# A change to a kernel

A Trainium2 kernel in raw Bass for eight cores. Each change is traced through the code before it is run; then its result is given, and at the end why.

## The inputs

From the reference program:

~~~python
kernel_name = 'mk_seq_postln_d1_jaxref_1024_aa1f2e'
def setup_inputs(seed: int = 0):
    np.random.seed(seed)
    _w = jnp.asarray
    def _L0_attn_setup():
        import jax, jax.numpy as jnp
        import numpy as np
        B, T, D = (8, 2048, 1024)
        K_SIZE = 1024
        key = jax.random.key(seed)
        ks = jax.random.split(key, 4)
        s = 0.02
        return {'minibatch': jax.random.normal(ks[0], (B, T, D), dtype=jnp.float32), 'Wq': jax.random.normal(ks[1], (D, K_SIZE), dtype=jnp.float32) * s, 'bq': jnp.zeros((K_SIZE,), dtype=jnp.float32), 'Wk': jax.random.normal(ks[2], (D, K_SIZE), dtype=jnp.float32) * s, 'bk': jnp.zeros((K_SIZE,), dtype=jnp.float32), 'Wv': jax.random.normal(ks[3], (D, D), dtype=jnp.float32) * s, 'bv': jnp.zeros((D,), dtype=jnp.float32)}
    _L0_attn_in = _L0_attn_setup()
    def _L0_ffn_setup():
        import jax, jax.numpy as jnp
        import numpy as np
        D_MODEL = 1024
        M = 64
        INNER = 16
        key = jax.random.key(seed)
        ks = jax.random.split(key, 9)
        def init(k, shape, fan_in):
            bound = 1.0 / np.sqrt(fan_in)
            return jax.random.uniform(k, shape, jnp.float32, -bound, bound)
        x = jax.random.normal(ks[0], (16, 4096, D_MODEL), dtype=jnp.float32)
        Win = init(ks[1], (D_MODEL, M), D_MODEL)
        bin_ = init(ks[2], (M,), D_MODEL)
        W1 = init(ks[3], (M, INNER), 1)
        b1 = init(ks[4], (M, INNER), 1)
        W2 = init(ks[5], (M, INNER), INNER)
        b2 = init(ks[6], (M,), INNER)
        Wout = init(ks[7], (M, D_MODEL), M)
        bout = init(ks[8], (D_MODEL,), M)
        return {'x': x, 'Win': Win, 'bin_': bin_, 'W1': W1, 'b1': b1, 'W2': W2, 'b2': b2, 'Wout': Wout, 'bout': bout}
    _L0_ffn_in = _L0_ffn_setup()
    _d = {
        "L0_attn_minibatch": _L0_attn_in["minibatch"],
        "L0_attn_Wq": _L0_attn_in["Wq"],
        "L0_attn_bq": _L0_attn_in["bq"],
        "L0_attn_Wk": _L0_attn_in["Wk"],
        "L0_attn_bk": _L0_attn_in["bk"],
        "L0_attn_Wv": _L0_attn_in["Wv"],
        "L0_attn_bv": _L0_attn_in["bv"],
        "L0_ffn_Win": _L0_ffn_in["Win"],
        "L0_ffn_bin_": _L0_ffn_in["bin_"],
        "L0_ffn_W1": _L0_ffn_in["W1"],
        "L0_ffn_b1": _L0_ffn_in["b1"],
        "L0_ffn_W2": _L0_ffn_in["W2"],
        "L0_ffn_b2": _L0_ffn_in["b2"],
        "L0_ffn_Wout": _L0_ffn_in["Wout"],
        "L0_ffn_bout": _L0_ffn_in["bout"],
    }
    _x0 = _d["L0_attn_minibatch"]
    _d["L0_attn_minibatch"] = jax.random.normal(jax.random.fold_in(jax.random.key(seed), 1), (8, 2048, 1024), dtype=_x0.dtype)
    del _x0
    return _d
~~~

## The kernel

This version passes the check below. Parts that the changes do not touch are left out, as marked.

~~~python
import numpy as np
import concourse.bass as bass
import concourse.mybir as mybir
from concourse.bass_utils import run_bass_kernel_spmd
from contextlib import ExitStack
F32 = mybir.dt.float32
BF16 = mybir.dt.bfloat16
AF = mybir.ActivationFunctionType
ALU = mybir.AluOpType
AX = mybir.AxisListType
T, D = 2048, 1024
NT, NDC = 16, 8
M, INNER = 64, 16
NXS = 8
VS = D + M
CW = [T - 128 * jc for jc in range(NT)]
COFF = [sum(CW[:jc]) for jc in range(NT)]
PTOT = sum(CW)
NCH = [2 if w > 1024 else 1 for w in CW]
CH0 = [sum(NCH[:jc]) for jc in range(NT)]
LATE = 12
TQ = {12: 0, 13: 0, 14: 0, 15: 2, 16: 5}
NRA = 5
BANK6, BANK7 = 6 * 512, 7 * 512
def chunk(jc, c):
    return COFF[jc] + 1024 * c, min(1024, CW[jc] - 1024 * c)
def big_slots():
    slot, n = {}, 0
    for s in range(LATE):
        for c in range(NCH[s]):
            slot["s", s, c] = n % 3
# ... lines 32 to 40 left out
    slot["o", 9] = slot["k", 15]
    for s in range(LATE, NT + 1):
        if s < NT:
            slot["s", s, 0] = 2
        slot["r", s - 1] = s % 2
        slot["o", s - 2] = 2
    slot["o", 15] = 1
    return slot
SLOT = big_slots()
BASE = [0, 1024, 2048]
def build_nc(debug=False):
    nc = bass.Bass("TRN2", target_bir_lowering=False)
    def din(name, shape):
        return nc.dram_tensor(name, shape, F32, kind="ExternalInput").ap()
# ... lines 55 to 72 left out
    z_h = nc.dram_tensor("z", [T, D], F32, kind="ExternalOutput").ap()
    left, right, sems = ExitStack(), ExitStack(), ExitStack()
    def sbl(name, shape, dtype):
        return left.enter_context(nc.sbuf_tensor(name + "_sb", shape, dtype, side="left"))
    def sem(name):
        return sems.enter_context(nc.semaphore(name))
    ps = left.enter_context(nc.psum_tensor("ps", [128, 4096], F32))
    xT = sbl("xT", [128, NDC * T], BF16)
    Kp = sbl("Kp", [128, NDC * T], BF16)
    V = sbl("V", [128, NT * VS], BF16)
    P = sbl("P", [128, PTOT], BF16)
    B = sbl("B", [128, NDC * D], BF16)
# ... lines 85 to 90 left out
    WU = sbl("WU", [128, NDC * 65], BF16)
# ... lines 92 to 104 left out
    c_s = sbl("c_s", [128, 16], F32)
    eps = sbl("eps", [128, 1], F32)
    nm0 = sbl("nm0", [128, 16], F32)
    nm1 = sbl("nm1", [128, 16], F32)
# ... lines 109 to 115 left out
    ysum = sbl("ysum", [128, 32], F32)
    nmean = sbl("nmean", [128, 32], F32)
    ssq = sbl("ssq", [128, 32], F32)
    lnv = sbl("lnv", [128, 32], F32)
    rstd = sbl("rstd", [128, 32], F32)
    sb2 = sbl("sb2", [128, 2 * 128], BF16)
    gTs = sbl("gTs", [M + 1, 2 * 128], BF16)
    r1 = ExitStack()
    wv = r1.enter_context(nc.sbuf_tensor("wv_sb", [128, NDC * D], BF16, side="right"))
    wkT = r1.enter_context(nc.sbuf_tensor("wkT_sb", [128, NDC * D], BF16, side="right"))
    wqT = r1.enter_context(nc.sbuf_tensor("wqT_sb", [128, NDC * D], BF16, side="right"))
# ... lines 127 to 135 left out
    bvrh = B[M:M + 1, 4096:5120]
    sWv = [[sem(f"sWv{vt}_{k}") for k in range(8)] for vt in range(2)]
    sX0 = [sem(f"sX0_{k}") for k in range(8)]
    sX1 = [sem(f"sX1_{k}") for k in range(8)]
    sX2 = [sem(f"sX2_{k}") for k in range(4)]
    sX3 = [sem(f"sX3_{k}") for k in range(4)]
    sBv, sWvT, aX1 = sem("sBv"), sem("sWvT"), sem("aX1")
    sWk = [sem(f"sWk{k}") for k in range(8)]
    sWq = [sem(f"sWq{k}") for k in range(8)]
    sCst, sFfn, sFb, sWin, sZst = sem("sCst"), sem("sFfn"), sem("sFb"), sem("sWin"), sem("sZst")
    sXs = [sem(f"sXs{k}") for k in range(NXS)]
    pV, pCs, pB, pW, pU, pK, pVw = (sem("pV"), sem("pCs"), sem("pB"), sem("pW"), sem("pU"),
                                    sem("pK"), sem("pVw"))
    pS, pSp, pR, pT, pG, pO = sem("pS"), sem("pSp"), sem("pR"), sem("pT"), sem("pG"), sem("pO")
    vX0, vV, vRep, vWc, vWu, vU, vVw, vSet, vOne = (
        sem("vX0"), sem("vV"), sem("vRep"), sem("vWc"), sem("vWu"), sem("vU"), sem("vVw"),
        sem("vSet"), sem("vOne"))
    vB1, vH, pB2 = sem("vB1"), sem("vH"), sem("pB2")
    vMax, vMin, vEb, vSum, vRc, vR0, vSc = (sem("vMax"), sem("vMin"), sem("vEb"), sem("vSum"),
                                            sem("vRc"), sem("vR0"), sem("vSc"))
    vY, vNm, vS, vG, vZp, vNm2, vZ = (sem("vY"), sem("vNm"), sem("vS"), sem("vG"), sem("vZp"),
                                      sem("vNm2"), sem("vZ"))
    aWv, aB, aK, aEx, aF0, aSq, aLn, aRs, aH, aSq2, aLn2, aRs2 = (
        sem("aWv"), sem("aB"), sem("aK"), sem("aEx"), sem("aF0"), sem("aSq"), sem("aLn"),
        sem("aRs"), sem("aH"), sem("aSq2"), sem("aLn2"), sem("aRs2"))
    pRh, pOh, vBn, vMv = sem("pRh"), sem("pOh"), sem("vBn"), sem("vMv")
    vRh, vZh, aNb, aZ = sem("vRh"), sem("vZh"), sem("aNb"), sem("aZ")
    vBr, pBv, aBv = sem("vBr"), sem("pBv"), sem("aBv")
    emptied = {}
    def pair(k):
        return ps[:, k * 1024:(k + 1) * 1024]
    csum = ps[:, BANK7:BANK7 + 64]
    bvwp = ps[:, BANK6 + 64:BANK6 + 128]
    wp, up, qkp = BANK6 + 128, BANK6 + 136, BANK6 + 144
    VWP = (1024, 1024 + 512, BANK6 + 256)
    BP = (0, 1, 2, 3, 0, 1, 2, 0)
    KP = (0, 1, 2, 0)
    VWT = ((0, 7), (7, 7), (14, 2))
    with nc.Block() as block:
        xT3 = xT[:, :].rearrange("p (c t) -> p c t", c=NDC)
        xt4 = xt_h.rearrange("b c p t -> b p c t")
        V3 = V[:, :].rearrange("p (t v) -> p t v", t=NT)
        WU3 = WU[:, :].rearrange("p (c m) -> p c m", c=NDC)
        @block.gpsimd
        def _(g):
            g.wait_ge(sX1[2], 16)
            for b, sXb in ((2, sX2), (3, sX3)):
                for k in range(4):
                    g.dma_start(out=xT3[:, 2 * k:2 * k + 2, b * 512:b * 512 + 512],
                                in_=xt4[b, :, 2 * k:2 * k + 2, :]).then_inc(sXb[k], 16)
            g.dma_start(out=bqkv[:, :], in_=bqkv_h).then_inc(sCst, 16)
            for kc in range(NDC):
                g.dma_start(out=wkT[:, kc * D:(kc + 1) * D],
                            in_=wkT_h[kc * 128:(kc + 1) * 128, :]).then_inc(sWk[kc], 16)
                g.dma_start(out=wqT[:, kc * D:(kc + 1) * D],
                            in_=wqT_h[kc * 128:(kc + 1) * 128, :]).then_inc(sWq[kc], 16)
            g.wait_ge(aX1, 8)
            g.dma_start(out=wvT.rearrange("p (c o) -> p c o", c=NDC),
                        in_=wvT_h.rearrange("(c p) o -> p c o", p=128)).then_inc(sWvT, 16)
            g.dma_start(out=mask[:, :], in_=mask_h).then_inc(sFfn, 16)
            g.dma_start(out=ident[:, :], in_=ident_h).then_inc(sFfn, 16)
            g.dma_start(out=wout[0:M, :], in_=wout_h).then_inc(sFfn, 16)
            g.dma_start(out=wout[M:M + 1, :], in_=boutr_h).then_inc(sFfn, 16)
        @block.tensor
        def _(t):
            def vmm(tt, vt, kc, k):
                return t.matmul(ps[:, k * 1024 + vt * 512:k * 1024 + vt * 512 + 512],
                                xT[:, kc * T + tt * 128:kc * T + tt * 128 + 128],
                                wv[:, kc * D + vt * 512:kc * D + vt * 512 + 512],
                                start=(kc == 0), stop=(kc == 7))
# ... lines 206 to 212 left out
            def vpass(b, vt):
                for kc in range(NDC):
                    landed(b, vt, kc)
                    for i in range(4):
                        if kc == 0 and b == 0 and i == 3:
                            t.wait_ge(aBv, 1)
                        if kc == 0 and b >= 1:
                            t.wait_ge(vV, 8 * (b - 1) + 4 * vt + i + 1)
                        ins = vmm(4 * b + i, vt, kc, i)
                        if kc == 7:
                            ins.then_inc(pV, 1)
            def landed(b, vt, kc):
                if b == 0:
                    if vt == 0:
                        t.wait_ge(vX0, kc + 1)
                    t.wait_ge(aWv, 8 * vt + kc + 1)
                if b == 1 and vt == 0:
                    t.wait_ge(aX1, kc + 1)
                if b >= 2 and vt == 0:
                    t.wait_ge((sX2, sX3)[b - 2][kc // 2], 16)
# ... lines 233 to 236 left out
            def bmm(dc, h, kc):
                o = BP[dc] * 1024 + h * 512
                return t.matmul(ps[:, o:o + 512],
                                wkT[:, kc * D + dc * 128:kc * D + dc * 128 + 128],
                                wqT[:, kc * D + h * 512:kc * D + h * 512 + 512],
                                start=(kc == 0), stop=(kc == 7))
# ... lines 243 to 338 left out
        def _(v):
            v.memset(onesm[:, :], -1.0 / D).then_inc(vOne, 1)
            v.memset(eps[:, :], 1e-5).then_inc(vSet, 1)
            v.memset(gTs[M:M + 1, :], 1.0).then_inc(vSet, 1)
            v.wait_ge(sBv, 16)
            v.tensor_copy(bvrh, bvrf).then_inc(vBr, 1)
            for kc in range(NDC):
                v.wait_ge(sX0[kc], 16)
                v.tensor_copy(xT3[:, kc, 0:512], x0f[:, kc * 512:(kc + 1) * 512]).then_inc(vX0, 1)
            v.wait_ge(aBv, 1)
            for n in range(32):
                tt, vt = 4 * (n // 8) + n % 4, n // 4 % 2
                v.wait_ge(pV, n + 1)
                v.tensor_tensor(V3[:, tt, vt * 512:vt * 512 + 512],
                                pair(n % 4)[:, vt * 512:vt * 512 + 512],
                                bvb[:, vt * 512:vt * 512 + 512], ALU.add).then_inc(vV, 1)
                if n == 19:
                    v.wait_ge(sWin, 16)
                    v.tensor_copy(winc2[:, :], winf).then_inc(vOne, 1)
            v.wait_ge(sFb, 64)
            v.scalar_tensor_tensor(b1x[:, :], w1c[:, :], bin2[:, 0:1], b1c[:, :],
                                   ALU.mult, ALU.add).then_inc(vB1, 1)
            v.wait_ge(vB1, 1)
            v.tensor_scalar(nb1[:, :], b1x[:, :], -1.0, None, ALU.mult).then_inc(vB1, 1)
            v.tensor_copy(b1h[:, :], b1x[:, :]).then_inc(vB1, 1)
            v.wait_ge(sCst, 16)
            v.tensor_copy(bkrep.rearrange("p (c m) -> p c m", c=NDC),
                          bk.unsqueeze(2).to_broadcast([128, NDC, 128])).then_inc(vRep, 1)
            v.tensor_copy(bvrep.rearrange("p (c m) -> p c m", c=NDC),
                          bv.unsqueeze(2).to_broadcast([128, NDC, 128])).then_inc(vRep, 1)
            v.wait_ge(pCs, 1)
            v.tensor_tensor(winc[:, :].rearrange("p (c m) -> p c m", c=NDC),
                            winf.rearrange("p (c m) -> p c m", c=NDC),
                            csum.unsqueeze(1).to_broadcast([128, NDC, M]),
                            ALU.add).then_inc(vWc, 1)
            v.wait_ge(vWc, 1)
            v.tensor_scalar(winc2[:, :], winc[:, :], 2.0, None, ALU.mult).then_inc(vWc, 1)
            v.wait_ge(pW, 1)
            v.tensor_copy(w_s[:, :], ps[:, wp:wp + 8]).then_inc(vWu, 1)
            v.tensor_copy(WU3[:, :, 64:65], ps[:, up:up + 8].unsqueeze(2)).then_inc(vWu, 1)
            v.tensor_copy(qk_s[:, :], ps[:, qkp:qkp + 1]).then_inc(vWu, 1)
            v.tensor_copy(bvw[:, :], bvwp).then_inc(vWu, 1)
            v.wait_ge(pU, 1)
            v.tensor_copy(WU3[:, :, 0:M],
                          ps[:, BANK7:BANK7 + 512].rearrange("p (c m) -> p c m", c=NDC)
                          ).then_inc(vU, 2)
            v.wait_ge(vWu, 4)
            for n in range(3):
                t0, nt = VWT[n]
                src = ps[:, VWP[n]:VWP[n] + nt * 65].rearrange("p (t m) -> p t m", t=nt)
                v.wait_ge(pVw, n + 1)
                v.tensor_scalar(c_s[:, t0:t0 + nt].unsqueeze(2), src[:, :, 64:65], qk_s[:, 0:1],
                                None, ALU.add).then_inc(vVw, 1)
                v.tensor_tensor(V3[:, t0:t0 + nt, D:VS], src[:, :, 0:M],
                                bvw[:, :].unsqueeze(1).to_broadcast([128, nt, M]),
                                ALU.add).then_inc(vVw, 1)
        def k_evac(a, n, k):
            nt, u = n // 4, n % 4
            a.wait_ge(pK, n + 1)
            for h in range(2):
                oc = 2 * u + h
                a.activation(Kp[:, oc * T + nt * 512:oc * T + nt * 512 + 512],
                             ps[:, k * 1024 + h * 512:k * 1024 + h * 512 + 512],
                             AF.Identity, bias=w_s[:, oc:oc + 1], scale=1.0).then_inc(aK, 1)
        @block.scalar
        def _(a):
            a.dma_start(out=bvrf, in_=bvr_h).then_inc(sBv, 16)
            for vt in range(2):
                for kc in range(NDC):
                    o = kc * D + vt * 512
                    a.wait_ge(sWv[vt][kc], 16)
                    a.activation(wv[:, o:o + 512], wvf[:, o:o + 512],
                                 AF.Identity).then_inc(aWv, 1)
                    if vt == 0 and kc == 0:
                        a.wait_ge(pBv, 1)
                        a.activation(bvb[:, :], pair(3), AF.Identity).then_inc(aBv, 1)
            for kc in range(NDC):
                a.wait_ge(sX1[kc], 16)
                a.activation(xT3[:, kc, 512:1024], x1f[:, kc * 512:(kc + 1) * 512],
                             AF.Identity).then_inc(aX1, 1)
            for dc in range(NDC):
                a.wait_ge(pB, dc + 1)
                a.activation(B[:, dc * D:(dc + 1) * D], pair(BP[dc]),
                             AF.Identity).then_inc(aB, 1)
            a.wait_ge(vWu, 1)
            for u in range(4):
                k_evac(a, u, KP[u])
        @block.sync
        def _(s):
            for kc in range(NDC):
                s.dma_start(out=wvf[:, kc * D:kc * D + 512],
                            in_=wv_h[0, kc, :, :]).then_inc(sWv[0][kc], 16)
                s.dma_start(out=x0f[:, kc * 512:(kc + 1) * 512],
                            in_=xt_h[0, kc, :, :]).then_inc(sX0[kc], 16)
            for kc in range(NDC):
                s.dma_start(out=wvf[:, kc * D + 512:(kc + 1) * D],
                            in_=wv_h[1, kc, :, :]).then_inc(sWv[1][kc], 16)
            for kc in range(NDC):
                s.dma_start(out=x1f[:, kc * 512:(kc + 1) * 512],
                            in_=xt_h[1, kc, :, :]).then_inc(sX1[kc], 16)
            s.wait_ge(vX0, 8)
            s.dma_start(out=winf, in_=win_h).then_inc(sWin, 16)
            s.dma_start(out=w1c[:, :], in_=w1c_h).then_inc(sFb, 16)
            s.dma_start(out=b1c[:, :], in_=b1c_h).then_inc(sFb, 16)
            s.dma_start(out=bin2[:, :], in_=bin_h).then_inc(sFb, 16)
            s.dma_start(out=b2c[:, :], in_=b2c_h).then_inc(sFb, 16)
        r1.close()
        def sbr(name, shape, dtype):
            return right.enter_context(nc.sbuf_tensor(name + "_sb", shape, dtype, side="right"))
        xs = sbr("xs", [128, NXS * D], F32)
        HT = sbr("HT", [128, 2 * D], BF16)
        junk = sbr("junk", [128, D], BF16)
        w2d = sbr("w2d", [128, 8 * 128], BF16)
        bst = sbr("bst", [128, 2, 12], F32)
        mv = sbr("mv", [128, 2, 2], F32)
        nb2 = sbr("nb2", [128, 1], F32)
        def xsl(it):
            return xs[:, (it % NXS) * D:(it % NXS + 1) * D]
        sp_ps = ps[:, BANK6:BANK6 + M]
        st_ps = ps[:, BANK7:BANK7 + 128]
        s2_ps = ps[:, BANK6 + 128:BANK6 + 256]
        def sb_tok(it):
            return sb2[:, (it % 2) * 128:(it % 2 + 1) * 128]
        g_ps = ps[:, BANK7 + 128:BANK7 + 256]
        g15_ps = ps[:, BASE[SLOT["r", 15]]:BASE[SLOT["r", 15]] + 128]
        @block.gpsimd
        def _(g):
            g.wait_ge(pU, 1)
            g.dma_start(out=w2d[:, :], in_=w2d_h).then_inc(sFfn, 16)
        @block.tensor
        def _(t):
            def into(k, done):
                t.wait_ge(*emptied[k])
                emptied[k] = done
            def score(jc, c):
                off, w = chunk(jc, c)
                i0 = jc * 128 + 1024 * c
                k = SLOT["s", jc, c]
                into(k, (aEx, CH0[jc] + c + 1))
                if c == 0 and jc % 4 == 0:
                    t.wait_ge(aK, 2 * jc + 8)
                for s0 in range(0, w, 512):
                    sw = min(512, w - s0)
                    diag = c == 0 and s0 == 0
                    for kc in range(NDC):
                        ins = t.matmul(ps[:, BASE[k] + s0:BASE[k] + s0 + sw],
                                       Kp[:, kc * T + jc * 128:kc * T + jc * 128 + 128],
                                       xT[:, kc * T + i0 + s0:kc * T + i0 + s0 + sw],
                                       start=(kc == 0), stop=(kc == 7 and not diag))
                    if diag:
                        ins = t.matmul(ps[:, BASE[k]:BASE[k] + 128], ident[:, :], mask[:, :],
                                       start=False, stop=True)
                ins.then_inc(pS, 1)
            def kprime(n):
                nt, u = n // 4, n % 4
                k = SLOT["k", n]
                into(k, (aK, 2 * n + 2))
                for h in range(2):
                    oc = 2 * u + h
                    for kc in range(NDC):
                        ins = t.matmul(ps[:, k * 1024 + h * 512:k * 1024 + h * 512 + 512],
                                       B[:, kc * D + oc * 128:kc * D + oc * 128 + 128],
                                       xT[:, kc * T + nt * 512:kc * T + nt * 512 + 512],
                                       start=(kc == 0), stop=(kc == 7))
                ins.then_inc(pK, 1)
            def read_s(it):
                if it == 0:
                    t.wait_ge(vVw, 6)
                else:
                    t.wait_ge(vS, it)
                for kc in range(NDC):
                    t.matmul(sp_ps, xT[:, kc * T + it * 128:kc * T + it * 128 + 128],
                             winc2[:, kc * M:(kc + 1) * M], start=(kc == 0), stop=False)
                for jc in range(it + 1):
                    o = COFF[jc] + (it - jc) * 128
                    ins = t.matmul(sp_ps, P[:, o:o + 128], V[:, jc * VS + D:(jc + 1) * VS],
                                   start=False, stop=(jc == it))
                ins.then_inc(pSp, 1)
            def read_v(it, vt, lo, hi):
                k = SLOT["r", it]
                if vt == 0 and lo == 0:
                    into(k, (vY, it + 1))
                for jc in range(lo, hi):
                    if vt == 0 and jc == it:
                        t.wait_ge(vSc, CH0[it] + NCH[it])
                    o = COFF[jc] + (it - jc) * 128
                    ins = t.matmul(ps[:, k * 1024 + vt * 512:k * 1024 + vt * 512 + 512],
                                   P[:, o:o + 128],
                                   V[:, jc * VS + vt * 512:jc * VS + vt * 512 + 512],
                                   start=(jc == 0), stop=(jc == it))
                if vt == 1 and hi == it + 1:
                    ins.then_inc(pR, 1)
                if it == 15 and vt == 0 and hi == 16:
                    ins.then_inc(pRh, 1)
            def ffn_t(it):
                t.wait_ge(vS, it + 1)
                if it == 0:
                    t.wait_ge(vB1, 4)
                t.matmul(s2_ps, sb_tok(it), ident[:, :], start=True, stop=True)
                t.matmul(st_ps, sb_tok(it), ident[:, :], start=True, stop=True).then_inc(pT, 1)
            def ffn_g(it):
                t.wait_ge(aH, NRA * (it + 1))
                t.wait_ge(vH, (8 - NRA) * (it + 1))
                for k in range(8):
                    ins = t.matmul(g_ps, w2d[:, k * 128:(k + 1) * 128],
                                   HT[:, (it % 2) * D + k * 128:(it % 2) * D + (k + 1) * 128],
                                   start=(k == 0), stop=(k == 7))
                ins.then_inc(pG, 1)
            def ffn_o(it):
                k = SLOT["o", it]
                t.wait_ge(vG, it + 1)
                into(k, (vZp, it + 1))
                for vt in range(2):
                    ins = t.matmul(ps[:, k * 1024 + vt * 512:k * 1024 + vt * 512 + 512],
                                   gTs[:, (it % 2) * 128:(it % 2 + 1) * 128],
                                   wout[:, vt * 512:(vt + 1) * 512], start=True, stop=True)
                    if it == 15 and vt == 0:
                        ins.then_inc(pOh, 1)
                ins.then_inc(pO, 1)
            def ffn_g_last(it):
                for n, k in enumerate((0, 5, 1, 6, 2, 7, 3, 4)):
                    if k < NRA:
                        t.wait_ge(aH, NRA * it + k + 1)
                    else:
                        t.wait_ge(vH, (8 - NRA) * it + k - NRA + 1)
                    ins = t.matmul(g15_ps, w2d[:, k * 128:(k + 1) * 128],
                                   HT[:, (it % 2) * D + k * 128:(it % 2) * D + (k + 1) * 128],
                                   start=(n == 0), stop=(n == 7))
                ins.then_inc(pG, 1)
# ... lines 568 to 573 left out
            ins.then_inc(pB2, 1)
            for s in range(LATE):
                for c in range(NCH[s]):
                    score(s, c)
                kprime(4 + s)
                if s == LATE - 1:
                    ffn_g(s - 3)
                if s >= 1:
                    read_v(s - 1, 0, 0, s)
                if s == LATE - 1:
                    ffn_o(s - 3)
                    ffn_t(s - 2)
                elif s >= 3:
                    ffn_g(s - 3)
                if s >= 1:
                    read_v(s - 1, 1, 0, s)
                if s == LATE - 1:
                    ffn_g(s - 2)
                if s >= 1:
                    read_s(s - 1)
                if s < LATE - 1:
                    if s >= 3:
                        ffn_o(s - 3)
                    if s >= 2:
                        ffn_t(s - 2)
            for s in range(LATE, NT + 1):
                read_v(s - 1, 0, 0, 2)
                ffn_o(s - 3)
                read_v(s - 1, 0, 2, s)
                if s < NT:
                    score(s, 0)
                tq = TQ[s]
                read_v(s - 1, 1, 0, tq)
                ffn_t(s - 2)
                read_v(s - 1, 1, tq, s)
                ffn_g(s - 2)
                read_s(s - 1)
            ffn_o(14)
            ffn_t(15)
            ffn_g_last(15)
            ffn_o(15)
        @block.vector
        def _(v):
            def smax(jc, c):
                off, w = chunk(jc, c)
                n = CH0[jc] + c
                b = BASE[SLOT["s", jc, c]]
                v.wait_ge(pS, n + 1)
                dst = (nm0, nm1)[c]
                v.tensor_reduce(dst[:, jc:jc + 1], ps[:, b:b + w],
                                AX.X, ALU.max, negate=True).then_inc(vMax, 1)
                if c == 1:
                    v.wait_ge(vMax, n + 1)
                    v.tensor_tensor(nmr[:, jc:jc + 1], nm0[:, jc:jc + 1], nm1[:, jc:jc + 1],
                                    ALU.min).then_inc(vMin, 1)
                    v.wait_ge(vMin, jc + 1)
                    src = nmr
                else:
                    v.wait_ge(vMax, n + 1)
                    src = nm0
                if jc == 0 and c == 0:
                    v.wait_ge(vVw, 6)
                v.scalar_tensor_tensor(eb[:, 2 * jc + c:2 * jc + c + 1], src[:, jc:jc + 1],
                                       c_s[:, jc:jc + 1], c_s[:, jc:jc + 1],
                                       ALU.subtract, ALU.add).then_inc(vEb, 1)
            def scale(jc):
                if NCH[jc] == 2:
                    v.wait_ge(aF0, jc + 1)
                    v.wait_ge(aEx, CH0[jc] + 2)
                    v.scalar_tensor_tensor(St[:, jc:jc + 1], S_s[:, 2 * jc:2 * jc + 1],
                                           f0[:, jc:jc + 1], S_s[:, 2 * jc + 1:2 * jc + 2],
                                           ALU.mult, ALU.add).then_inc(vSum, 1)
                    v.wait_ge(vSum, jc + 1)
                    v.reciprocal(R1[:, jc:jc + 1], St[:, jc:jc + 1]).then_inc(vRc, 1)
                    v.wait_ge(vRc, jc + 1)
                    v.tensor_tensor(R0[:, jc:jc + 1], R1[:, jc:jc + 1], f0[:, jc:jc + 1],
                                    ALU.mult).then_inc(vR0, 1)
                    off, w = chunk(jc, 1)
                    v.tensor_scalar(P[:, off:off + w], P[:, off:off + w], R1[:, jc:jc + 1],
                                    1.0 / 32.0, ALU.mult, ALU.mult).then_inc(vSc, 1)
                    v.wait_ge(vR0, jc + 1)
                    off, w = chunk(jc, 0)
                    v.tensor_scalar(P[:, off:off + w], P[:, off:off + w], R0[:, jc:jc + 1],
                                    1.0 / 32.0, ALU.mult, ALU.mult).then_inc(vSc, 1)
                else:
                    v.wait_ge(aEx, CH0[jc] + 1)
                    v.reciprocal(R1[:, jc:jc + 1], S_s[:, 2 * jc:2 * jc + 1]).then_inc(vRc, 1)
                    v.wait_ge(vRc, jc + 1)
                    off, w = chunk(jc, 0)
                    v.tensor_scalar(P[:, off:off + w], P[:, off:off + w], R1[:, jc:jc + 1],
                                    1.0 / 32.0, ALU.mult, ALU.mult).then_inc(vSc, 1)
            def resid(it):
                v.wait_ge(sXs[it % NXS], 16 * (it // NXS + 1))
                v.wait_ge(pR, it + 1)
                v.scalar_tensor_tensor(xsl(it), xsl(it), 2.0, pair(SLOT["r", it]),
                                       ALU.mult, ALU.add,
                                       accum_out=ysum[:, it:it + 1]).then_inc(vY, 1)
                v.wait_ge(vY, it + 1)
                v.tensor_scalar(nmean[:, it:it + 1], ysum[:, it:it + 1], -1.0 / D, None,
                                ALU.mult).then_inc(vNm, 1)
            def sev(it):
                v.wait_ge(aRs, it + 1)
                v.wait_ge(pSp, it + 1)
                if it >= 2:
                    v.wait_ge(pT, it - 1)
                v.tensor_scalar(sb_tok(it).rearrange("p (h m) -> p h m", h=2),
                                sp_ps.unsqueeze(1).to_broadcast([128, 2, M]),
                                rstd[:, it:it + 1], None, ALU.mult).then_inc(vS, 1)
            def gev(it):
                v.wait_ge(pG, it + 1)
                if it >= 2:
                    v.wait_ge(pO, it - 1)
                v.tensor_scalar(gTs[0:M, (it % 2) * 128:(it % 2) * 128 + 128],
                                (g15_ps if it == 15 else g_ps)[0:M, :],
                                b2x[:, 0:1], None, ALU.add).then_inc(vG, 1)
            def vrelu(it):
                v.wait_ge(pT, it + 1)
                if it >= 2:
                    v.wait_ge(pG, it - 1)
                for k in range(NRA, 8):
                    v.tensor_scalar(HT[:, (it % 2) * D + k * 128:(it % 2) * D + (k + 1) * 128],
                                    s2_ps, w1c[:, k:k + 1], nb1[:, k:k + 1],
                                    ALU.mult, ALU.max).then_inc(vH, 1)
            def zpre(it):
                zsum(it)
                zmean(it)
            def zsum(it):
                v.wait_ge(pO, it + 1)
                v.scalar_tensor_tensor(xsl(it), xsl(it), rstd[:, it:it + 1],
                                       pair(SLOT["o", it]), ALU.mult, ALU.add,
                                       accum_out=ysum[:, 16 + it:17 + it]).then_inc(vZp, 1)
            def zmean(it):
                v.wait_ge(vZp, it + 1)
                v.tensor_scalar(nmean[:, 16 + it:17 + it], ysum[:, 16 + it:17 + it], -1.0 / D,
                                None, ALU.mult).then_inc(vNm2, 1)
            def half(a, h):
                return a[:, h * 512:(h + 1) * 512]
            def resid_half(it, h):
                if h == 0:
                    v.wait_ge(sXs[it % NXS], 16 * (it // NXS + 1))
                    v.wait_ge(pRh, 1)
                else:
                    v.wait_ge(pR, it + 1)
                v.scalar_tensor_tensor(half(xsl(it), h), half(xsl(it), h), 2.0,
                                       half(pair(SLOT["r", it]), h),
                                       ALU.mult, ALU.add).then_inc(vRh, 1)
                v.wait_ge(vRh, h + 1)
                v.bn_stats(bst[:, 0, 6 * h:6 * h + 6], half(xsl(it), h)).then_inc(vBn, 1)
            def zpre_half(it, h):
                if h == 0:
                    v.wait_ge(pOh, 1)
                else:
                    v.wait_ge(pO, it + 1)
                v.scalar_tensor_tensor(half(xsl(it), h), half(xsl(it), h), rstd[:, it:it + 1],
                                       half(pair(SLOT["o", it]), h), ALU.mult, ALU.add
                                       ).then_inc(vZh, 1)
                v.wait_ge(vZh, h + 1)
                v.bn_stats(bst[:, 1, 6 * h:6 * h + 6], half(xsl(it), h)).then_inc(vBn, 1)
            def moments(n):
                v.wait_ge(vBn, 2 * n + 2)
                v.bn_aggr(mv[:, n, :], bst[:, n, :]).then_inc(vMv, 1)
            def norm2_half(it, h):
                v.wait_ge(aRs2, it + 1)
                v.tensor_scalar(half(xsl(it), h), half(xsl(it), h), mv[:, 1, 0:1],
                                rstd[:, 16 + it:17 + it], ALU.subtract, ALU.mult).then_inc(vZ, 1)
            def norm2(it):
                v.wait_ge(aRs2, it + 1)
                v.tensor_scalar(xsl(it), xsl(it), nmean[:, 16 + it:17 + it],
                                rstd[:, 16 + it:17 + it], ALU.add, ALU.mult).then_inc(vZ, 1)
            v.wait_ge(pB2, 1)
            v.tensor_tensor(b2x[:, :], b2c[:, :], ps[0:M, BANK7:BANK7 + 1],
                            ALU.add).then_inc(vB1, 1)
            v.wait_ge(vB1, 4)
            for s in range(LATE):
                if s >= 3:
                    vrelu(s - 3)
                if s >= 2:
                    resid(s - 2)
                if s >= 4:
                    zpre(s - 4)
                smax(s, 0)
                if s >= 2:
                    sev(s - 2)
                if NCH[s] == 2:
                    smax(s, 1)
                if s == LATE - 1:
                    gev(s - 3)
                if s >= 4:
                    norm2(s - 4)
                if 3 <= s < LATE - 1:
                    gev(s - 3)
                scale(s)
                if s == LATE - 1:
                    vrelu(s - 2)
                    zpre(s - 3)
                    gev(s - 2)
            for s in range(LATE, NT + 1):
                resid(s - 2)
                zpre(s - 3)
                sev(s - 2)
                vrelu(s - 2)
                if s < NT:
                    smax(s, 0)
                norm2(s - 4)
                if s < NT:
                    gev(s - 2)
                    scale(s)
            resid_half(15, 0)
            resid_half(15, 1)
            moments(0)
            gev(14)
            sev(15)
            vrelu(15)
            zsum(14)
            gev(15)
            zmean(14)
            norm2(13)
            zpre_half(15, 0)
            zpre_half(15, 1)
            moments(1)
            norm2_half(15, 0)
            norm2_half(15, 1)
        @block.scalar
        def _(a):
            def sexp(jc, c):
                off, w = chunk(jc, c)
                n = CH0[jc] + c
                b = BASE[SLOT["s", jc, c]]
                a.wait_ge(vEb, n + 1)
                a.activation(P[:, off:off + w], ps[:, b:b + w], AF.Exp,
                             bias=eb[:, 2 * jc + c:2 * jc + c + 1], scale=1.0,
                             accum_out=S_s[:, 2 * jc + c:2 * jc + c + 1]).then_inc(aEx, 1)
                if c == 1:
                    a.activation(f0[:, jc:jc + 1], nm0[:, jc:jc + 1], AF.Exp,
                                 bias=nmr[:, jc:jc + 1], scale=-1.0).then_inc(aF0, 1)
            def stat1(it):
                a.wait_ge(vNm, it + 1)
                if it >= 1:
                    a.wait_ge(aSq, it)
                a.activation(junk[:, :], xsl(it), AF.Square, bias=nmean[:, it:it + 1],
                             scale=1.0, accum_out=ssq[:, it:it + 1]).then_inc(aSq, 1)
                a.wait_ge(aSq, it + 1)
                a.activation(lnv[:, it:it + 1], ssq[:, it:it + 1], AF.Ln,
                             bias=eps[:, 0:1], scale=1.0 / D).then_inc(aLn, 1)
                a.wait_ge(aLn, it + 1)
                a.activation(rstd[:, it:it + 1], lnv[:, it:it + 1], AF.Exp,
                             scale=-0.5).then_inc(aRs, 1)
            def stat2(it):
                a.wait_ge(vNm2, it + 1)
                if it >= 1:
                    a.wait_ge(aSq2, it)
                a.activation(junk[:, :], xsl(it), AF.Square, bias=nmean[:, 16 + it:17 + it],
                             scale=1.0, accum_out=ssq[:, 16 + it:17 + it]).then_inc(aSq2, 1)
                a.wait_ge(aSq2, it + 1)
                a.activation(lnv[:, 16 + it:17 + it], ssq[:, 16 + it:17 + it], AF.Ln,
                             bias=eps[:, 0:1], scale=1.0 / D).then_inc(aLn2, 1)
                a.wait_ge(aLn2, it + 1)
                a.activation(rstd[:, 16 + it:17 + it], lnv[:, 16 + it:17 + it], AF.Exp,
                             scale=-0.5).then_inc(aRs2, 1)
            def root(it, n, sLn, sRs):
                a.wait_ge(vMv, n + 1)
                a.activation(lnv[:, 16 * n + it:16 * n + it + 1], mv[:, n, 1:2], AF.Ln,
                             bias=eps[:, 0:1], scale=1.0).then_inc(sLn, 1)
                a.wait_ge(sLn, it + 1)
                a.activation(rstd[:, 16 * n + it:16 * n + it + 1],
                             lnv[:, 16 * n + it:16 * n + it + 1], AF.Exp,
                             scale=-0.5).then_inc(sRs, 1)
            def relu(it):
                a.wait_ge(pT, it + 1)
                if it >= 2:
                    a.wait_ge(pG, it - 1)
                for k in range(NRA):
                    a.activation(HT[:, (it % 2) * D + k * 128:(it % 2) * D + (k + 1) * 128],
                                 st_ps, AF.Relu, bias=b1x[:, k:k + 1],
                                 scale=w1c[:, k:k + 1]).then_inc(aH, 1)
            a.wait_ge(vSet, 1)
            a.wait_ge(vB1, 4)
            for s in range(LATE):
                if s >= 3:
                    relu(s - 3)
                if s >= 2:
                    stat1(s - 2)
                sexp(s, 0)
                if s >= 4:
                    stat2(s - 4)
                if NCH[s] == 2:
                    sexp(s, 1)
                k_evac(a, 4 + s, SLOT["k", 4 + s])
                if s == LATE - 1:
                    relu(s - 2)
                    stat2(s - 3)
            for s in range(LATE, NT):
                stat1(s - 2)
                relu(s - 2)
                sexp(s, 0)
                stat2(s - 3)
            stat1(14)
            relu(14)
            stat2(13)
            root(15, 0, aLn, aRs)
            relu(15)
            stat2(14)
            a.wait_ge(aRs2, 15)
            a.activation(nb2[:, :], nmean[:, 30:31], AF.Identity,
                         scale=rstd[:, 30:31]).then_inc(aNb, 1)
            a.wait_ge(aNb, 1)
            a.activation(xsl(14), xsl(14), AF.Identity, bias=nb2[:, 0:1],
                         scale=rstd[:, 30:31]).then_inc(aZ, 1)
            root(15, 1, aLn2, aRs2)
        @block.sync
        def _(s):
            s.wait_ge(pU, 1)
            for it in range(NXS):
                s.dma_start(out=xsl(it), in_=x_h[it * 128:(it + 1) * 128, :]
                            ).then_inc(sXs[it], 16)
            for it in range(NT):
                if it == NT - 1:
                    for h in range(2):
                        s.wait_ge(vZ, it + h)
                        s.dma_start(out=z_h[it * 128:(it + 1) * 128, h * 512:(h + 1) * 512],
                                    in_=xsl(it)[:, h * 512:(h + 1) * 512]).then_inc(sZst, 16)
                    break
                if it == NT - 2:
                    s.wait_ge(aZ, 1)
                else:
                    s.wait_ge(vZ, it + 1)
                s.dma_start(out=z_h[it * 128:(it + 1) * 128, :], in_=xsl(it)).then_inc(sZst, 16)
                if it + NXS < NT:
                    s.wait_ge(sZst, 16 * (it + 1))
                    s.dma_start(out=xsl(it + NXS),
                                in_=x_h[(it + NXS) * 128:(it + NXS + 1) * 128, :]
                                ).then_inc(sXs[it % NXS], 16)
            s.wait_ge(sZst, 16 * (NT + 1))
    right.close()
    left.close()
    sems.close()
    return nc
def _host_layout(inputs):
    f32 = np.float32
    def get(name):
        return np.asarray(inputs[name], dtype=f32)
    def by_half(a):
        return a.reshape(M, 8, 2).transpose(2, 0, 1).reshape(128, 8)
    w2d = np.zeros((2, M, 8, 2 * M), dtype=f32)
    rows = np.arange(M)
    w2 = by_half(get("L0_ffn_W2")).reshape(2, M, 8)
    for hh in range(2):
        w2d[hh, rows, :, rows] = w2[hh]
        w2d[hh, rows, :, M + rows] = w2[hh]
    at = np.arange(128)
    d = {
        "wqT": get("L0_attn_Wq").T,
# ... lines 926 to 932 left out
        "bin2": np.tile(get("L0_ffn_bin_").reshape(M, 1), (2, 1)),
# ... lines 934 to 938 left out
        "boutr": get("L0_ffn_bout").reshape(1, D),
        "mask": np.where(at[None, :] >= at[:, None], f32(0.0), f32(-1e30)),
        "ident": np.eye(128, dtype=f32),
    }
    return {k: np.ascontiguousarray(a) for k, a in d.items()}
def kernel(**inputs):
    xfull = np.ascontiguousarray(np.asarray(inputs["L0_attn_minibatch"], dtype=np.float32))
# ... lines 946 to 954 left out
    res = run_bass_kernel_spmd(nc, in_maps, core_ids=list(range(8)))
    return np.stack([np.asarray(r["z"], dtype=np.float32) for r in res.results], axis=0)
~~~

## The check

Each version is built for the chip and then run in the instruction-level simulator with its race detector on. The run must end, and the outputs must be finite and agree with the reference within bounds. A version can fail by a data race, a semaphore race, a deadlock, NaN or inf, wrong values, a read of memory that it has not written, or a refusal by the build. The simulator fills memory that was never written with NaN and refuses most reads of bytes that still belong to an earlier tile.

## Change 1, to the kernel above

~~~diff
--- before.py
+++ after.py
@@ -19,7 +19,7 @@
 NCH = [2 if w > 1024 else 1 for w in CW]
 CH0 = [sum(NCH[:jc]) for jc in range(NT)]
 LATE = 12
-TQ = {12: 0, 13: 0, 14: 0, 15: 2, 16: 5}
+TQ = {12: 0, 13: 0, 14: 0, 15: 2}
 NRA = 5
 BANK6, BANK7 = 6 * 512, 7 * 512
 def chunk(jc, c):
@@ -159,7 +159,7 @@
         sem("aWv"), sem("aB"), sem("aK"), sem("aEx"), sem("aF0"), sem("aSq"), sem("aLn"),
         sem("aRs"), sem("aH"), sem("aSq2"), sem("aLn2"), sem("aRs2"))
     pRh, pOh, vBn, vMv = sem("pRh"), sem("pOh"), sem("vBn"), sem("vMv")
-    vRh, vZh, aNb, aZ = sem("vRh"), sem("vZh"), sem("aNb"), sem("aZ")
+    vRh, vZh, aRl, aRt, aNb, aZ = sem("vRh"), sem("vZh"), sem("aRl"), sem("aRt"), sem("aNb"), sem("aZ")
     vBr, pBv, aBv = sem("vBr"), sem("pBv"), sem("aBv")
     emptied = {}
     def pair(k):
@@ -449,9 +449,9 @@
         HT = sbr("HT", [128, 2 * D], BF16)
         junk = sbr("junk", [128, D], BF16)
         w2d = sbr("w2d", [128, 8 * 128], BF16)
-        bst = sbr("bst", [128, 2, 12], F32)
-        mv = sbr("mv", [128, 2, 2], F32)
-        nb2 = sbr("nb2", [128, 1], F32)
+        bst = sbr("bst", [128, 3, 18], F32)
+        mv = sbr("mv", [128, 3, 2], F32)
+        nb2 = sbr("nb2", [128, 2], F32)
         def xsl(it):
             return xs[:, (it % NXS) * D:(it % NXS + 1) * D]
         sp_ps = ps[:, BANK6:BANK6 + M]
@@ -517,7 +517,7 @@
             def read_v(it, vt, lo, hi):
                 k = SLOT["r", it]
                 if vt == 0 and lo == 0:
-                    into(k, (vY, it + 1))
+                    into(k, (vY, it + 1) if it < 14 else (vRh, 2))
                 for jc in range(lo, hi):
                     if vt == 0 and jc == it:
                         t.wait_ge(vSc, CH0[it] + NCH[it])
@@ -528,8 +528,17 @@
                                    start=(jc == 0), stop=(jc == it))
                 if vt == 1 and hi == it + 1:
                     ins.then_inc(pR, 1)
-                if it == 15 and vt == 0 and hi == 16:
+                if it >= 14 and vt == 0 and hi == it + 1:
                     ins.then_inc(pRh, 1)
+            def read_c(it, c, w, lo, hi):
+                b = BASE[SLOT["r", it]] + c
+                for jc in range(lo, hi):
+                    o = COFF[jc] + (it - jc) * 128
+                    ins = t.matmul(ps[:, b:b + w], P[:, o:o + 128],
+                                   V[:, jc * VS + c:jc * VS + c + w],
+                                   start=(jc == 0), stop=(jc == it))
+                if hi == it + 1:
+                    ins.then_inc(pRh if c + w < D else pR, 1)
             def ffn_t(it):
                 t.wait_ge(vS, it + 1)
                 if it == 0:
@@ -596,19 +605,29 @@
                         ffn_o(s - 3)
                     if s >= 2:
                         ffn_t(s - 2)
-            for s in range(LATE, NT + 1):
+            for s in range(LATE, NT):
                 read_v(s - 1, 0, 0, 2)
                 ffn_o(s - 3)
                 read_v(s - 1, 0, 2, s)
-                if s < NT:
-                    score(s, 0)
+                score(s, 0)
                 tq = TQ[s]
                 read_v(s - 1, 1, 0, tq)
                 ffn_t(s - 2)
                 read_v(s - 1, 1, tq, s)
                 ffn_g(s - 2)
                 read_s(s - 1)
+            read_v(15, 0, 0, 2)
+            ffn_o(13)
+            read_v(15, 0, 2, 7)
+            ffn_t(14)
+            read_v(15, 0, 7, 16)
+            read_c(15, 512, 384, 0, 3)
+            ffn_g(14)
+            read_c(15, 512, 384, 3, 9)
             ffn_o(14)
+            read_c(15, 512, 384, 9, 16)
+            read_c(15, 896, 128, 0, 16)
+            read_s(15)
             ffn_t(15)
             ffn_g_last(15)
             ffn_o(15)
@@ -672,7 +691,10 @@
                 v.tensor_scalar(nmean[:, it:it + 1], ysum[:, it:it + 1], -1.0 / D, None,
                                 ALU.mult).then_inc(vNm, 1)
             def sev(it):
-                v.wait_ge(aRs, it + 1)
+                if it < 14:
+                    v.wait_ge(aRs, it + 1)
+                else:
+                    v.wait_ge(aRt, it - 13)
                 v.wait_ge(pSp, it + 1)
                 if it >= 2:
                     v.wait_ge(pT, it - 1)
@@ -708,17 +730,20 @@
                                 None, ALU.mult).then_inc(vNm2, 1)
             def half(a, h):
                 return a[:, h * 512:(h + 1) * 512]
-            def resid_half(it, h):
-                if h == 0:
+            def resid_part(it, n, c, w):
+                if n == 0:
                     v.wait_ge(sXs[it % NXS], 16 * (it // NXS + 1))
-                    v.wait_ge(pRh, 1)
+                if c + w < D:
+                    v.wait_ge(pRh, it - 13 + n)
                 else:
                     v.wait_ge(pR, it + 1)
-                v.scalar_tensor_tensor(half(xsl(it), h), half(xsl(it), h), 2.0,
-                                       half(pair(SLOT["r", it]), h),
+                m = 2 * (it - 14) + n
+                v.scalar_tensor_tensor(xsl(it)[:, c:c + w], xsl(it)[:, c:c + w], 2.0,
+                                       pair(SLOT["r", it])[:, c:c + w],
                                        ALU.mult, ALU.add).then_inc(vRh, 1)
-                v.wait_ge(vRh, h + 1)
-                v.bn_stats(bst[:, 0, 6 * h:6 * h + 6], half(xsl(it), h)).then_inc(vBn, 1)
+                v.wait_ge(vRh, m + 1)
+                v.bn_stats(bst[:, it - 14, 6 * n:6 * n + 6],
+                           xsl(it)[:, c:c + w]).then_inc(vBn, 1)
             def zpre_half(it, h):
                 if h == 0:
                     v.wait_ge(pOh, 1)
@@ -728,13 +753,13 @@
                                        half(pair(SLOT["o", it]), h), ALU.mult, ALU.add
                                        ).then_inc(vZh, 1)
                 v.wait_ge(vZh, h + 1)
-                v.bn_stats(bst[:, 1, 6 * h:6 * h + 6], half(xsl(it), h)).then_inc(vBn, 1)
-            def moments(n):
-                v.wait_ge(vBn, 2 * n + 2)
-                v.bn_aggr(mv[:, n, :], bst[:, n, :]).then_inc(vMv, 1)
+                v.bn_stats(bst[:, 2, 6 * h:6 * h + 6], half(xsl(it), h)).then_inc(vBn, 1)
+            def moments(n, parts, done):
+                v.wait_ge(vBn, done)
+                v.bn_aggr(mv[:, n, :], bst[:, n, 0:6 * parts]).then_inc(vMv, 1)
             def norm2_half(it, h):
-                v.wait_ge(aRs2, it + 1)
-                v.tensor_scalar(half(xsl(it), h), half(xsl(it), h), mv[:, 1, 0:1],
+                v.wait_ge(aRt, 3)
+                v.tensor_scalar(half(xsl(it), h), half(xsl(it), h), mv[:, 2, 0:1],
                                 rstd[:, 16 + it:17 + it], ALU.subtract, ALU.mult).then_inc(vZ, 1)
             def norm2(it):
                 v.wait_ge(aRs2, it + 1)
@@ -767,30 +792,35 @@
                     vrelu(s - 2)
                     zpre(s - 3)
                     gev(s - 2)
-            for s in range(LATE, NT + 1):
+            for s in range(LATE, NT):
                 resid(s - 2)
                 zpre(s - 3)
+                norm2(s - 4)
                 sev(s - 2)
                 vrelu(s - 2)
-                if s < NT:
-                    smax(s, 0)
-                norm2(s - 4)
-                if s < NT:
-                    gev(s - 2)
-                    scale(s)
-            resid_half(15, 0)
-            resid_half(15, 1)
-            moments(0)
+                smax(s, 0)
+                if s == 15:
+                    resid_part(14, 0, 0, 512)
+                gev(s - 2)
+                scale(s)
+            resid_part(14, 1, 512, 512)
+            moments(0, 2, 2)
+            sev(14)
+            zpre(13)
+            vrelu(14)
+            norm2(12)
             gev(14)
+            resid_part(15, 0, 0, 512)
+            resid_part(15, 1, 512, 384)
+            resid_part(15, 2, 896, 128)
+            moments(1, 3, 5)
             sev(15)
+            zpre(14)
             vrelu(15)
-            zsum(14)
             gev(15)
-            zmean(14)
-            norm2(13)
             zpre_half(15, 0)
             zpre_half(15, 1)
-            moments(1)
+            moments(2, 2, 7)
             norm2_half(15, 0)
             norm2_half(15, 1)
         @block.scalar
@@ -830,14 +860,21 @@
                 a.wait_ge(aLn2, it + 1)
                 a.activation(rstd[:, 16 + it:17 + it], lnv[:, 16 + it:17 + it], AF.Exp,
                              scale=-0.5).then_inc(aRs2, 1)
-            def root(it, n, sLn, sRs):
+            def root(n, col):
                 a.wait_ge(vMv, n + 1)
-                a.activation(lnv[:, 16 * n + it:16 * n + it + 1], mv[:, n, 1:2], AF.Ln,
-                             bias=eps[:, 0:1], scale=1.0).then_inc(sLn, 1)
-                a.wait_ge(sLn, it + 1)
-                a.activation(rstd[:, 16 * n + it:16 * n + it + 1],
-                             lnv[:, 16 * n + it:16 * n + it + 1], AF.Exp,
-                             scale=-0.5).then_inc(sRs, 1)
+                a.activation(lnv[:, col:col + 1], mv[:, n, 1:2], AF.Ln,
+                             bias=eps[:, 0:1], scale=1.0).then_inc(aRl, 1)
+                a.wait_ge(aRl, n + 1)
+                a.activation(rstd[:, col:col + 1], lnv[:, col:col + 1], AF.Exp,
+                             scale=-0.5).then_inc(aRt, 1)
+            def norm2(it):
+                j = it - 13
+                a.wait_ge(aRs2, it + 1)
+                a.activation(nb2[:, j:j + 1], nmean[:, 16 + it:17 + it], AF.Identity,
+                             scale=rstd[:, 16 + it:17 + it]).then_inc(aNb, 1)
+                a.wait_ge(aNb, j + 1)
+                a.activation(xsl(it), xsl(it), AF.Identity, bias=nb2[:, j:j + 1],
+                             scale=rstd[:, 16 + it:17 + it]).then_inc(aZ, 1)
             def relu(it):
                 a.wait_ge(pT, it + 1)
                 if it >= 2:
@@ -867,19 +904,15 @@
                 relu(s - 2)
                 sexp(s, 0)
                 stat2(s - 3)
-            stat1(14)
+            root(0, 14)
             relu(14)
             stat2(13)
-            root(15, 0, aLn, aRs)
+            norm2(13)
+            root(1, 15)
             relu(15)
             stat2(14)
-            a.wait_ge(aRs2, 15)
-            a.activation(nb2[:, :], nmean[:, 30:31], AF.Identity,
-                         scale=rstd[:, 30:31]).then_inc(aNb, 1)
-            a.wait_ge(aNb, 1)
-            a.activation(xsl(14), xsl(14), AF.Identity, bias=nb2[:, 0:1],
-                         scale=rstd[:, 30:31]).then_inc(aZ, 1)
-            root(15, 1, aLn2, aRs2)
+            norm2(14)
+            root(2, 31)
         @block.sync
         def _(s):
             s.wait_ge(pU, 1)
@@ -889,12 +922,12 @@
             for it in range(NT):
                 if it == NT - 1:
                     for h in range(2):
-                        s.wait_ge(vZ, it + h)
+                        s.wait_ge(vZ, it - 1 + h)
                         s.dma_start(out=z_h[it * 128:(it + 1) * 128, h * 512:(h + 1) * 512],
                                     in_=xsl(it)[:, h * 512:(h + 1) * 512]).then_inc(sZst, 16)
                     break
-                if it == NT - 2:
-                    s.wait_ge(aZ, 1)
+                if it >= NT - 3:
+                    s.wait_ge(aZ, it - 12)
                 else:
                     s.wait_ge(vZ, it + 1)
                 s.dma_start(out=z_h[it * 128:(it + 1) * 128, :], in_=xsl(it)).then_inc(sZst, 16)
~~~

### Trace

1. The diff, hunk by hunk.
- `TQ` loses key 16.
- Two semaphores are added, `aRl` and `aRt`.
- `bst` becomes [128,3,18], `mv` [128,3,2], `nb2` [128,2].
- `read_v`: tile 14 and later register `(vRh, 2)` in `emptied`, and `pRh` now fires for tiles 14 and 15. `read_c` is new.
- The tensor loop stops at s=15, and the s=16 trip is written out with new splits.
- Vector: `sev` waits on `aRt` from tile 14, `resid_part` and `moments` are rewritten, and norm2 moves ahead of sev.
- Scalar: `root(n, col)` and `norm2(it)` are new, and `stat1(14)` is gone.
- Sync: `vZ` and `aZ` counts shift.

2. Slots. For s in 12..16: `slot["r", s-1] = s % 2`, so r11=0, r12=1, r13=0, r14=1, r15=0. The o slots for 10..14 are 2, o15 is 1, and scores 12..15 use 2. Slot k covers floats k*1024 to k*1024+1023, banks 2k and 2k+1. For tile 15, c=512 w=384 and c=896 w=128 both lie in bank 1.

3. Does the second group in bank 1 break the first? `read_c(15, 512, 384, 9, 16)` ends its group before `read_c(15, 896, 128, 0, 16)` starts. The second start clears the bits of bank 1 but no data, and the first group adds nothing later. Its columns are disjoint, so the sums survive.

4. Can the vector engine read bank 1 while PE writes it? `resid_part(15, 1, 512, 384)` waits for `c + w < D`: 896 < 1024, so `v.wait_ge(pRh, it - 13 + n)` = 3. The pRh increments are: tile 14 half 0 (1), tile 15 half 0 (2), `read_c` 384 (3). After the third, PE goes straight on to `read_c(15, 896, 128, 0, 16)`, 16 matmuls into columns 896 to 1023 of the same bank, all 128 partitions. Vector then executes a `scalar_tensor_tensor` over `pair(0)[:, 512:896]`, bank 1, all four quadrants. Nothing orders that read against those matmuls: PE waits for nothing between the groups, and vector waits for 3 only. The Trainium skill's page "PSUM — Partial Sum Buffer" says that a TensorE write and a VectorE read in one bank and quadrant at the same time raise `PSUM_COLLISION`, disjoint columns included.

5. Is vector late enough that the overlap never happens? Vector before that has `gev(14)`, which waits pG 15, issued by `ffn_g(14)` before `read_c(..., 3, 9)`. `resid_part(15, 0)` waits pRh 2, earlier still. `zpre(13)` needs pO 14, also earlier. Vector therefore can be waiting at pRh 3 when it fires. The 16 matmuls of width 128 take about 16 × 56 ns, near 0.9 us. Vector's backlog (zpre 13, vrelu 14, gev 14, resid_part 15,0) might run past, but no wait enforces it.

6. Does the passing code have a similar same-bank overlap elsewhere? Old tile 15 halves were in separate banks 0 and 1. BANK6 holds `sp_ps` and `s2_ps`, BANK7 `st_ps` and `g_ps`. `ffn_t(it)` writes both after vS it+1; `read_s` waits `vS, it`. `ffn_g` writes BANK7 after aH 5(it+1), so relu reads are over; vH covers s2 reads. `read_s(it)` writes BANK6 beside vrelu reads of s2_ps: at s=11 `ffn_t(9)`, then `ffn_g(9)` waits vH, then `read_s(10)`. At s<11 the order at trip s is ffn_g(s-3), read_s(s-1), ffn_t(s-2), so vrelu(s-3) is finished first. `gev` reads BANK7 before the next `ffn_t`? gev(it) precedes `ffn_o`, which waits vG. So the baseline keeps each bank exclusive, also against `ffn_t`.

7. The new tail against that rule. `ffn_t(14)` waits vS 15; `sev(14)` needs pSp 15, from `read_s(14)` at s=15. `ffn_g(14)` waits aH 75 and vH 45. `gev(14)` reads BANK7, `ffn_o(14)` waits vG 15. `read_s(15)` writes BANK6 after vH 45, clean. `ffn_t(15)` waits vS 16. `ffn_g_last` writes `g15_ps`, bank 0 of slot 0; resid_part(15,0) finished before sev(15), hence before ffn_t(15). Ordered.

8. Slot hand-over. `read_v(14, 0, 0, 2)` registers `(vRh, 2)` for slot 1, taken up by `ffn_o(15)` as `into(1, (vZp, 16))`. vRh 2 is met after both parts of tile 14; fine. Slot 0 for tile 15 waits `(vY, 14)` from tile 13: `resid(13)` runs at s=15, vY 14. Slot 2: `ffn_o(13)` waits score 15's aEx; ffn_o(14) waits vZp 14 from `zpre(13)`. Vector runs zpre(13) before gev(14). No cycle.

9. Deadlock elsewhere. Vector at s=15: `smax(15)` waits pS, PE's score(15) follows `read_v(14,0,2,15)`, where jc=14 waits vSc for scale(14), done at s=14. `resid_part(14,0)` waits pRh 1, before that score. `gev(13)` waits pG 14 from ffn_g(13), fed by sev(13) and vrelu(13) earlier on vector. `norm2(s-4)` moved earlier: norm2(11) at s=15 needs aRs2 12, and scalar's stat2(11) falls at s=14. It closes.

10. Scalar tail: root(0,14) waits vMv 1; sev(14) waits `aRt` 1; stat2(13) waits vNm2 14 from zpre(13); vrelu(14) waits pT 15. norm2(13) on scalar gives aZ 1. root(1) waits vMv 2, then aRt 2, sev(15). stat2(14): `aSq2` 14 met. relu(15) waits pT 16. root(2,31) gives aRt 3, as `norm2_half` waits. zpre(14) reads `rstd[:, 14]`, with aRt 1 waited on by sev(14).

11. vector bn counts: vBn 2, then 5, then 7, match. `bn_aggr` over parts 512, 384, 128 uses unequal counts; each bn_stats record carries counts if the six-field format is as usual; the Trainium skill does not say. vZ: norm2 for 0..12 gives 13, halves 14 and 15. Sync waits `it - 1 + h` = 14, 15; tile 12 waits 13; tiles 13, 14 wait aZ 1, 2. Matches.

12. Weighing: semaphores and counts close throughout. The open place is step 4, PE writing 896..1023 of bank 1 while vector reads 512..895 of it, with no wait in either direction. It is unordered on every schedule, and a real overlap is plausible since vector may already be parked at pRh 3. A detector that works on exact bytes would see disjoint columns and let it go; one that works by bank reports it. The forecast is a data race in the form of a PSUM bank conflict; a pass would rest on byte-exact detection and `bn_aggr` weighting by count.

Verdict before the run: it fails with a data race (chance of passing: 36 in 100).

### Result

The version failed with a data race.

~~~text
PsumBankConflict: PSUM bank conflict (core 0): DVE READ(ps) and the earlier PE WRITE(ps) both use PSUM bank 1, partitions 0-31, and nothing orders them: the earlier instruction is PE instruction #2033 and engine DVE is only synchronized with PE instructions through #2017.
Prior Instruction I-2640 :  PE Matmult out=[dt.float32@ps_set+896:[[4096, 128], [1, 128]]] in=[dt.bfloat16@V_sb_set+17216:[[17408, 128], [1, 128]], dt.bfloat16@P_sb_set+17280:[[17408, 128], [1, 128]]] start_tensor_calc=False stop_tensor_calc=True tile_size=(128, 128) tile_position=(0, 0)  update:S[pR]++1
Current Instruction I-3262 : DVE TensorScalarPtr out=[dt.float32@xs_sb_set+7680:[[8192, 128], [1, 384]]] in=[dt.float32@xs_sb_set+7680:[[8192, 128], [1, 384]], 2, dt.float32@ps_set+512:[[4096, 128], [1, 384]]] op0=AluOpType.mult reverse0=False op1=AluOpType.add reverse1=False apply_transpose=False is_tensor_scalar_addr=False is_scalar_tensor_tensor=True is_tensor_tensor_scan=False negate_second_output=False  update:S[vRh]++1
  Fi
~~~

## Trying a fix

Step 4 found it: PE I-2640 writes columns 896 to 1023 while DVE I-3262 reads 512 to 895, both in bank 1. The tail needs another bank; slot 1 is empty at vRh 2, and `ffn_o(15)` must then wait for vRh 5. Waiting for pR instead would undo the early part.

~~~diff
--- before.py
+++ after.py
@@ -532,5 +532,8 @@
                     ins.then_inc(pRh, 1)
             def read_c(it, c, w, lo, hi):
-                b = BASE[SLOT["r", it]] + c
+                k = SLOT["r", it] if c + w < D else SLOT["o", it]
+                if c + w == D:
+                    into(k, (vRh, 5))
+                b = BASE[k] + c
                 for jc in range(lo, hi):
                     o = COFF[jc] + (it - jc) * 128
@@ -740,5 +743,5 @@
                 m = 2 * (it - 14) + n
                 v.scalar_tensor_tensor(xsl(it)[:, c:c + w], xsl(it)[:, c:c + w], 2.0,
-                                       pair(SLOT["r", it])[:, c:c + w],
+                                       pair(SLOT["o" if n == 2 else "r", it])[:, c:c + w],
                                        ALU.mult, ALU.add).then_inc(vRh, 1)
                 v.wait_ge(vRh, m + 1)
~~~

The tail goes to bank 3 after vRh 2, so the 384-column read keeps bank 1 to itself. The tail read raises vRh to 5, which comes before `sev(15)`, so the new wait in `ffn_o(15)` closes no cycle. The remaining risks are a later conflict that the first hid and `bn_aggr` over the unequal counts 512, 384 and 128. The traced waits close elsewhere, so a pass is likely. Chance of passing: 85 in 100.

The patched version passed the check.

The pass confirms that moving the tail to bank 3 removes the conflict; the patched version was not run on a chip. The patch cures the fault and keeps the early read. The try says "`ffn_o(15)` must then wait for vRh 5", but no added wait was needed for that: its `t.wait_ge(vG, it + 1)`, at 16, already stands behind that read, and vG 15 likewise behind vRh 2, so the new waits only state existing order. No run tested a hunk alone.

## Why change 1 failed

The Trainium skill's page "PSUM — Partial Sum Buffer" decides the case: TensorE and the Vector engine need an order within one bank and quadrant, whether or not their columns are disjoint. The earlier kernel gave tile 15 two halves of 512 columns, one per bank. On a chip, by that page, accesses that overlap in time raise `PSUM_COLLISION` and can corrupt the read.

The trace in hindsight. The verdict was right. Step 4 decided it, with the right pair, bank and counts.

Step 5 is false where it says "Vector's backlog (zpre 13, vrelu 14, gev 14, resid_part 15,0) might run past, but no wait enforces it". `ffn_o(14)` has `t.wait_ge(vG, it + 1)`, 15, and stands before `read_c(15, 512, 384, 9, 16)`; so `zpre(13)`, `vrelu(14)` and `gev(14)` are over before pRh 3. Of that list only `resid_part(15, 0, 0, 512)` can remain, which makes the overlap likelier.

The result settles step 12's doubt: for accesses of two different engines to PSUM, the detector works by bank and 32-partition quadrant, not by exact bytes. On step 11's doubt about `bn_aggr` over 512, 384 and 128, the patched version keeps those parts and its outputs stay within the bounds in the simulator; the pass alone does not prove the weighting exact.

To carry over. When a matmul output is split into smaller column groups so that a reader can start early, check that each early-signalled group and the groups still to be written lie in different PSUM banks or in different 32-partition quadrants, or that a wait orders the read against the later writes; disjoint columns of one bank and quadrant do not suffice.
